# A change to a kernel

A Trainium2 kernel in raw Bass. Each change is traced through the code before it is run; then its result is given, and at the end why.

## The inputs

From the reference program:

~~~python
kernel_name = 'mk_conv_preact_d2_conv_nchw256_7bfb95'
~~~

The reference program's inputs, by name, type and shape:

~~~text
x: float32 [4, 256, 64, 64]
L0_conv_gamma: float32 [256]
L0_conv_beta: float32 [256]
L0_conv_w_qkv: float32 [384, 256]
L0_conv_w_out: float32 [256, 128]
L0_conv_b_out: float32 [256]
L1_conv_w_off: float32 [18, 256, 3, 3]
L1_conv_b_off: float32 [18]
L1_conv_w: float32 [256, 256, 3, 3]
L1_conv_b: float32 [256]
L1_conv_gn_w: float32 [256]
L1_conv_gn_b: float32 [256]
~~~

## The kernel

This version passes the check below. Parts that the changes do not touch are left out, as marked.

~~~python
import concourse.bass as bass
from concourse import mybir
from contextlib import ExitStack
F32 = mybir.dt.float32
F16 = mybir.dt.float16
I32 = mybir.dt.int32
U32 = mybir.dt.uint32
RMAX = bass.bass_isa.ReduceOp.max
ACT = mybir.ActivationFunctionType
ALU = mybir.AluOpType
AX = mybir.AxisListType
B, C, H, W = 4, 256, 64, 64
P = 128
CC = C // P
N = H * W
NC = 512
CHUNKS = N // NC
HEADS, DH = 4, 32
HID = HEADS * DH
SCALE = DH ** -0.5
JT = N // P
K, TAPS = 3, 9
HP, WP = H + 2, W + 2
EPS = 1e-5
GROUP = C // 32
TILES = N // P
LEAD = WP + 1
PTILES = HP * WP // P
PGROUPS = [4] * (PTILES // 4) + [PTILES % 4]
OFFS = 2 * TAPS
CT = NC // P
SUBS = 2
STEPS = SUBS * TAPS
ST = CT // SUBS
MAX_UNITS = CT * HEADS * CHUNKS
LIFT = 2.0 ** 11
ONE = 2.0 ** 15
ROWS = 3 * DH + 3
RING = 3
SUMG = 2
NCORN = 6
NEG_AT = JT - HEADS
SLOTS = STEPS + 2
FROM = 2
SLOT_OF = {FROM + v * (JT - 2 - FROM) // SLOTS: v for v in range(SLOTS)}
def max_plan(conv):
    plan, left = [0] * JT, MAX_UNITS
    for jt in range(FROM, NEG_AT):
        plan[jt] = min(left, (5 if jt in SLOT_OF else 5) if conv else 5)
        left -= plan[jt]
    assert left == 0
    return plan
def build(nc, x, gamma, beta, wqkvT, woutT, bout, woffT, boff, wcT, bconv, gnw, gnb,
          ident_c, gmean_c, all_c, base_c, out):
    xv = x.rearrange("b (cc p) h w -> b p cc (h w)", p=P)
    ov = out.rearrange("b (cc p) h w -> b p cc (h w)", p=P)
    qkp = nc.dram_tensor("qk_parts", (2, 2, HID, N), F16).ap()
    x1s = nc.dram_tensor("x1_scratch", (B, P, CC, N), F32).ap()
    ys = nc.dram_tensor("y_scratch", (P, CC, N), F32).ap()
    tab = nc.dram_tensor("corner_table", (LEAD + HP * WP, 4 * C), F32).ap()
    ctx = ExitStack()
    with ctx:
        def sb(name, shape, dt=F32):
            return ctx.enter_context(nc.sbuf_tensor(name, shape, dt))
        ident = sb("ident", [P, P])
        identh = sb("identh", [P, P], F16)
        gmean = sb("gmean", [P, P])
        allmean = sb("allmean", [P, P])
        ones = sb("ones", [P, DH])
        base = sb("base", [P, TILES, OFFS])
        wqkv = sb("wqkv", [P, CC, 3 * HID])
        wout = sb("wout", [P, C])
        woff = sb("woff", [P, CC * TAPS, DH])
        wc = sb("wc", [P, CC * TAPS, C])
        vecs = sb("vecs", [P, 6, CC])
        v_gamma, v_beta, v_bout, v_bconv, v_gnw, v_gnb = (vecs[:, i, :] for i in range(6))
        v_boff = sb("v_boff", [P, 1])
        kk = sb("kk", [P, HP * WP * CC * 2], F16)
        kst = kk[:, 0:HEADS * N].rearrange("p (h j) -> p h j", h=HEADS)
        qkf = kk[:, 0:2 * 2 * N].bitcast(F32).rearrange("p (w n) -> p w n", w=2)
        h1 = kk[:, :].bitcast(F32).rearrange("p (cc y x) -> p cc y x", cc=CC, x=WP)
# ... lines 82 to 84 left out
        quarter = [wide[:, i * HEADS * NC:(i + 1) * HEADS * NC] for i in range(4)]
        vsb = sb("vsb", [P, JT, HID])
        qn = sb("qn", [P, HEADS, NC], F16)
        qc = sb("qc", [P, HEADS, NC], F16)
        pflat = [sb(f"probs{i}", [P, HEADS * NC])[:, :] for i in range(2)] + [quarter[0]]
        probs = [t.rearrange("p (h n) -> p h n", h=HEADS) for t in pflat]
        psums = [t.rearrange("p (h n) -> p h n", h=HEADS) for t in quarter[1:3]]
        parts = [sb(f"parts{i}", [P, 2, NC], F16) for i in range(4)]
# ... lines 93 to 122 left out
        ps = ctx.enter_context(nc.psum_tensor("ps", [P, 8, NC], F32))
        banks = [ps[:, i, :] for i in range(8)]
        S, MX = banks[0:2], banks[2:4]
        PV, SUM, VT, Y = banks[4:8]
        WIDE = [ps[:, 2 * i:2 * i + 2, :].rearrange("p b n -> p (b n)") for i in range(3)]
        VB = banks[6:8]
        sems = []
        def sem(name):
            s = ctx.enter_context(nc.semaphore(name))
            sems.append(s)
            return s
# ... lines 134 to 147 left out
        mx_full, mx_read, neg_ready = sem("mx_full"), sem("mx_read"), sem("neg_ready")
        s_full, exp_done, p_used = (sem(n) for n in ("s_full", "exp_done", "p_used"))
        attn_ready, proj_full, x1_ready = sem("attn_ready"), sem("proj_full"), sem("x1_ready")
        idx_ready, w_ready, blend_chain = sem("idx_ready"), sem("w_ready"), sem("blend_chain")
        sum_used, offT_read = sem("sum_used"), sem("offT_read")
        gathered = [sem(f"gathered{i}") for i in range(NCORN)]
        p_added, first_corner = sem("p_added"), sem("first_corner")
        blended, vt_full, vt_sb, conv_done, y_ready = (
            sem(n) for n in ("blended", "vt_full", "vt_sb", "conv_done", "y_ready"))
# ... lines 157 to 161 left out
        def clear():
            nc.gpsimd.dma_reset(range(gathered[0].num, gathered[-1].num + 1))
            nc.gpsimd.sem_clear(range(sems[0].num, sems[-1].num + 1))
            nc.all_engine_barrier()
        def linker(dve):
            n = [0]
            def link(ins):
                n[0] += 1
                ins.then_inc(chain, 1)
                dve.wait_ge(chain, n[0])
            return link
        def dve_moments(link, stats):
            for c in range(CC):
                link(nc.vector.bn_aggr(mv[:, c, :], stats[:, c, :, :].rearrange("p a s -> p (a s)")))
            link(nc.vector.tensor_tensor(mom[:, 1, :], mv[:, :, 0], mv[:, :, 0], ALU.mult))
            link(nc.vector.tensor_tensor(mom[:, 1, :], mom[:, 1, :], mv[:, :, 1], ALU.add))
            nc.vector.tensor_copy(mom[:, 0, :], mv[:, :, 0]).then_inc(mom_ready, 1)
        def pe_group_means(pe, n):
            pe.wait_ge(mom_ready, n)
            nc.tensor.matmul(VT[:, 0:2 * CC], gmean[:, :], mom[:, :, :].rearrange("p s c -> p (s c)"),
                             start=True, stop=True).then_inc(grp_ready, 1)
        def act_root(act, n):
            act.wait_ge(root_in, n)
            nc.scalar.activation(sm[:, 1, :], sm[:, 0, :], ACT.Sqrt).then_inc(root_out, 1)
        def dve_rsqrt(dve, link, out_ap, n):
            dve.wait_ge(root_out, n)
            link(nc.vector.reciprocal(sm[:, 2, :], sm[:, 1, :]))
            link(nc.vector.tensor_tensor(sm[:, 3, :], sm[:, 2, :], sm[:, 2, :], ALU.mult))
            link(nc.vector.tensor_tensor(sm[:, 3, :], sm[:, 3, :], sm[:, 0, :], ALU.mult))
            link(nc.vector.tensor_scalar(sm[:, 3, :], sm[:, 3, :], -0.5, 1.5, ALU.mult, ALU.add))
            link(nc.vector.tensor_tensor(out_ap, sm[:, 3, :], sm[:, 2, :], ALU.mult))
        def dve_group_var(dve, link, n):
            dve.wait_ge(grp_ready, n)
            link(nc.vector.tensor_copy(gm[:, :, :].rearrange("p s c -> p (s c)"), VT[:, 0:2 * CC]))
            link(nc.vector.tensor_tensor(sm[:, 4, :], gm[:, 0, :], gm[:, 0, :], ALU.mult))
            link(nc.vector.tensor_tensor(sm[:, 5, :], gm[:, 1, :], sm[:, 4, :], ALU.subtract))
            nc.vector.tensor_scalar(sm[:, 0, :], sm[:, 5, :], EPS, None, ALU.add).then_inc(root_in, 1)
        def dve_affine(link, dst, rate, weight, bias, done):
            if weight is not None:
                link(nc.vector.tensor_tensor(dst[:, 0, :], rate, weight, ALU.mult))
            link(nc.vector.tensor_tensor(sm[:, 7, :], gm[:, 0, :], dst[:, 0, :], ALU.mult))
            if bias is None:
                nc.vector.tensor_scalar(dst[:, 1, :], sm[:, 7, :], -1.0, None, ALU.mult).then_inc(done, 1)
            else:
                nc.vector.tensor_tensor(dst[:, 1, :], bias, sm[:, 7, :], ALU.subtract).then_inc(done, 1)
        with nc.Block() as block:
            @block.sync
            def _(sp):
                loads = [(ident[:, :], ident_c), (gmean[:, :], gmean_c), (allmean[:, :], all_c),
                         (base[:, :, :], base_c), (wqkv[:, :, :], wqkvT), (wout[:, :], woutT),
                         (wc[:, :, :], wcT)]
                loads += [(vecs[:, i, :], v) for i, v in enumerate((gamma, beta, bout, bconv, gnw, gnb))]
                for dst, src in loads:
                    sp.dma_start(dst, src).then_inc(loaded, 16)
                sp.wait_ge(ones_set, 3)
                sp.dma_start(woff[:, :, 0:OFFS], woffT).then_inc(loaded, 16)
                for t in range(4):
                    sp.dma_start(v_boff[DH * t:DH * t + OFFS, :], boff).then_inc(loaded, 16)
                n = 16 * (len(loads) + 5)
                sp.wait_ge(ring_zero, 1)
                rows = LEAD + HP * WP - PTILES * P
                sp.dma_start(tab[PTILES * P:LEAD + HP * WP, :], corners[0][0:rows, :]).then_inc(stored[0], 16)
                sp.dma_start(tab[0:LEAD, :], corners[0][0:LEAD, :]).then_inc(stored[0], 16)
                sp.wait_ge(stored[0], 32)
                sp.wait_ge(loaded, n)
            @block.gpsimd
            def _(pool):
                nc.gpsimd.memset(ones[:, :], 1.0).then_inc(ones_set, 1)
                nc.gpsimd.memset(woff[:, :, :], 0.0).then_inc(ones_set, 1)
                nc.gpsimd.memset(v_boff[:, :], 0.0).then_inc(ones_set, 1)
                nc.gpsimd.memset(corners[0][:, :], 0.0).then_inc(ring_zero, 1)
            @block.vector
            def _(dve):
                dve.wait_ge(loaded, 16 * 18)
                nc.vector.tensor_copy(identh[:, :], ident[:, :]).then_inc(chain, 1)
        clear()
        def load_q(sp, n):
            cols = bass.ds(n * NC, NC)
            for r, part in enumerate((0, 0, 1)):
                sp.dma_start(qn[DH * r:DH * (r + 1), :, :],
                             qkp[0, part, :, cols].rearrange("(h c) j -> c h j", h=HEADS)).then_inc(q_loaded, 16)
        def pe_max(pe, u, MX=MX):
            t, h, j = u // (HEADS * CHUNKS), u // CHUNKS % HEADS, u % CHUNKS
            if u >= len(MX):
                pe.wait_ge(mx_read, u - len(MX) + 1)
            nc.tensor.matmul(MX[u % len(MX)], qn[0:3 * DH, h, t * P:(t + 1) * P], kst[0:3 * DH, h, j * NC:(j + 1) * NC],
                             start=True, stop=True).then_inc(mx_full, 1)
        def dve_max(dve, u, MX=MX):
            dve.wait_ge(mx_full, u + 1)
            nc.vector.reduce_max(mx[:, u // CHUNKS, u % CHUNKS:u % CHUNKS + 1], MX[u % len(MX)],
                                 AX.X).then_inc(mx_read, 1)
        def dve_neg(dve, link, units, per_row):
            dve.wait_ge(mx_read, units)
            link(nc.vector.reduce_max(neg[:, :], mx[:, :, 0:per_row], AX.X))
            link(nc.vector.tensor_scalar(neg[:, :], neg[:, :], -1.0 / ONE, None, ALU.mult))
            link(nc.vector.tensor_copy(negp[:, :, 0], neg[:, :]))
            link(nc.vector.tensor_tensor(neg2[:, :], neg[:, :], negp[:, :, 0], ALU.subtract))
            link(nc.vector.tensor_copy(negp[:, :, 1], neg2[:, :]))
            nc.vector.tensor_tensor(negp[:, :, 2], neg2[:, :], negp[:, :, 1], ALU.subtract).then_inc(neg_ready, 1)
        def pe_neg(pe, h, units):
            if h == 0:
                pe.wait_ge(neg_ready, 1)
            if h >= 2:
                pe.wait_ge(mx_read, units + h - 1)
            for t in range(CT):
                ins = nc.tensor.matmul(MX[h % 2][3 * DH:ROWS, t * P:(t + 1) * P], negp[:, t * HEADS + h, :],
                                       identh[:, :], start=True, stop=True, tile_position=(0, 3 * DH))
            ins.then_inc(mx_full, 1)
        def dve_neg_rows(dve, h, units):
            dve.wait_ge(mx_full, units + h + 1)
            nc.vector.tensor_copy(qn[3 * DH:ROWS, h, :], MX[h % 2][3 * DH:ROWS, :]).then_inc(mx_read, 1)
        def dve_take_q(dve):
            nc.vector.tensor_copy(qc[0:ROWS, :, :], qn[0:ROWS, :, :])
        PAIRS = CHUNKS // 2
        PUNITS = CT * HEADS * PAIRS
        VUNITS = JT // 4
        def first_max(b, fb):
            with nc.Block() as block:
                @block.sync
                def _(sp):
                    if fb is not None:
                        finish_loads(sp, fb)
                @block.tensor
                def _(pe):
                    if fb is not None:
                        pe_group_means(pe, 1)
                    if b is not None:
                        for u in range(PUNITS):
                            th, j = divmod(u, PAIRS)
                            t, h = divmod(th, HEADS)
                            if u >= 3:
                                pe.wait_ge(mx_read, u - 2)
                            for i in range(2):
                                cols = slice((2 * j + i) * NC, (2 * j + i + 1) * NC)
                                ins = nc.tensor.matmul(WIDE[u % 3][:, i * NC:(i + 1) * NC],
                                                       qn[0:3 * DH, h, t * P:(t + 1) * P], kst[0:3 * DH, h, cols],
                                                       start=True, stop=True)
                            ins.then_inc(mx_full, 1)
                        for h in range(HEADS):
                            pe_neg(pe, h, PUNITS)
                @block.scalar
                def _(act):
                    if fb is not None:
                        act_root(act, 1)
                        act.wait_ge(aff_ready, 1)
                        for i in range(CHUNKS):
                            finish_act(act, i)
                @block.vector
                def _(dve):
                    link = linker(dve)
                    if fb is not None:
                        dve_moments(link, st)
                        dve_group_var(dve, link, 1)
                        dve_rsqrt(dve, link, sm[:, 6, :], 1)
                        dve_affine(link, aff, sm[:, 6, :], v_gnw, v_gnb, aff_ready)
                    if b is not None:
                        for u in range(PUNITS):
                            dve.wait_ge(mx_full, u + 1)
                            nc.vector.reduce_max(mx[:, u // PAIRS, u % PAIRS:u % PAIRS + 1], WIDE[u % 3], AX.X)\
                                .then_inc(mx_read, 1)
                            if fb is not None and u % 8 == 7:
                                finish_dve(dve, u // 8)
                        dve_neg(dve, link, PUNITS, PAIRS)
                        for h in range(HEADS):
                            dve_neg_rows(dve, h, PUNITS)
                        dve.wait_ge(mx_read, PUNITS + HEADS)
                        dve_take_q(dve)
                    else:
                        for n in range(CHUNKS):
                            finish_dve(dve, n)
            clear()
        fbufs = [t.rearrange("p (a c n) -> p a c n", a=2, c=CC) for t in pflat[0:2]]
        def finish_loads(sp, b):
            def load(n):
                if n >= 2:
                    sp.wait_ge(stored[n % 2], 16 * (n // 2))
                cols = slice(n * NC, (n + 1) * NC)
                sp.dma_start(fbufs[n % 2][:, 0, :, :], ys[:, :, cols]).then_inc(in_loaded[n % 2], 16)
                sp.dma_start(fbufs[n % 2][:, 1, :, :], x1s[b, :, :, cols]).then_inc(in_loaded[n % 2], 16)
            load(0)
            for n in range(CHUNKS):
                if n + 1 < CHUNKS:
                    load(n + 1)
                sp.wait_ge(out_ready[n % 2], CC * (n // 2 + 1))
                sp.dma_start(ov[b, :, :, n * NC:(n + 1) * NC], fbufs[n % 2][:, 0, :, :]).then_inc(stored[n % 2], 16)
            for i in range(2):
                sp.wait_ge(stored[i], 16 * CHUNKS // 2)
        def finish_act(act, n):
            act.wait_ge(in_loaded[n % 2], 32 * (n // 2 + 1))
            for c in range(CC):
                nc.scalar.activation(fbufs[n % 2][:, 1, c, :], fbufs[n % 2][:, 1, c, :], ACT.Identity,
                                     bias=aff[:, 1, c:c + 1]).then_inc(norm_act, 1)
        def finish_dve(dve, n):
            dve.wait_ge(norm_act, CC * (n + 1))
            for c in range(CC):
                y = fbufs[n % 2][:, 0, c, :]
                nc.vector.scalar_tensor_tensor(y, y, aff[:, 0, c:c + 1], fbufs[n % 2][:, 1, c, :],
                                               ALU.mult, ALU.add).then_inc(out_ready[n % 2], 1)
        def chunk(b, ic, attn, prev, nxt, conv):
            plan = max_plan(conv) if nxt else [0] * JT
            slot = SLOT_OF if conv else {}
            mx_banks = MX if conv else MX + [VT, Y]
            with nc.Block() as block:
                @block.sync
                def _(sp):
                    if prev:
                        sp.dma_start(xr[:, :, :], xv[b, :, :, bass.ds(ic * NC - NC, NC)]).then_inc(loaded, 16)
                    if nxt:
                        load_q(sp, ic + 1)
                    if prev:
                        sp.wait_ge(x1_ready, CC)
                        sp.dma_start(x1s[b, :, :, bass.ds(ic * NC - NC, NC)], xr[:, :, :]).then_inc(stored[0], 16)
                    if conv:
                        for s in range(SUBS):
                            sp.wait_ge(y_ready, CC * (s + 1))
                            sp.dma_start(ys[:, :, bass.ds(ic * NC + s * ST * P, ST * P)], yc[s][:, :, :])\
                                .then_inc(stored[1], 16)
                    if prev:
                        sp.wait_ge(stored[0], 16)
                    if nxt:
                        sp.wait_ge(q_loaded, 16 * 3)
                    if conv:
                        sp.wait_ge(stored[1], 16 * SUBS)
                @block.gpsimd
                def _(pool):
                    if conv:
                        nc.gpsimd.tensor_copy(idxc[:, :], widx[:, :, :].rearrange("p t k -> p (t k)")
                                              [:, bass.ds(ic * CT * TAPS, CT * TAPS)]).then_inc(idx_ready, 1)
                        pool.wait_ge(idx_ready, 1)
                    def gather(s):
                        for i in range(ST):
                            u = s * ST + i
                            col = (s // TAPS * ST + i) * TAPS + s % TAPS
                            if u >= NCORN:
                                pool.wait_ge(blended, u - NCORN + 1)
                            nc.gpsimd.indirect_dma_start(
                                corners[u % NCORN][:, :], None, tab,
                                bass.IndirectOffsetOnAxis(ap=idxc[:, col:col + 1].bitcast(U32), axis=0))\
                                .then_inc(gathered[u % NCORN], 16)
                    ahead = NCORN // ST
                    if conv:
                        for s in range(ahead):
                            gather(s)
                    for jt in range(JT):
                        g, r = divmod(jt, SUMG)
                        if attn and r and jt < JT - SUMG:
                            n = g * (SUMG - 1) + r - 1
                            pool.wait_ge(exp_done, HEADS * (jt + 1))
                            if r == 1 and g >= 2:
                                pool.wait_ge(sum_used, g - 1)
                            if r > 1:
                                pool.wait_ge(p_added, n)
                            left = probs[(jt - 1) % RING] if r == 1 else psums[g % 2]
                            nc.gpsimd.tensor_tensor(psums[g % 2], left, probs[jt % RING], ALU.add).then_inc(p_added, 1)
                        v = slot.get(jt)
                        if v is not None and v + ahead < STEPS:
                            gather(v + ahead)
                    if conv:
                        for i in range(NCORN):
                            pool.wait_ge(gathered[i], 16 * (ST * STEPS // NCORN))
                @block.scalar
                def _(act):
                    if conv:
                        act.wait_ge(w_ready, 1)
                    def first(s):
                        if s >= 3:
                            act.wait_ge(vt_full, s - 2)
                        for i in range(ST):
                            u = s * ST + i
                            col = (s // TAPS * ST + i) * TAPS + s % TAPS
                            act.wait_ge(gathered[u % NCORN], 16 * (u // NCORN + 1))
                            nc.scalar.activation(vpix[s % 3][:, i, :], corners[u % NCORN][:, 0:C], ACT.Copy,
                                                 scale=wcur[:, 0, col:col + 1]).then_inc(first_corner, 1)
                    def evacuate(s):
                        act.wait_ge(vt_full, s + 1)
                        if s >= 2:
                            act.wait_ge(conv_done, s - 1)
                        nc.scalar.activation(vT[s % 2][:, :, :].rearrange("p c n -> p (c n)"), VT,
                                             ACT.Copy).then_inc(vt_sb, 1)
                    def finish(sub):
                        act.wait_ge(conv_done, TAPS * (sub + 1))
                        for o in range(CC):
                            nc.scalar.activation(yc[sub][:, o, :], Y[:, o * ST * P:(o + 1) * ST * P], ACT.Identity,
                                                 bias=v_bconv[:, o:o + 1]).then_inc(y_ready, 1)
                    for jt in range(JT):
                        v = slot.get(jt)
                        for h in range(HEADS):
                            if attn:
                                u = jt * HEADS + h
                                if h == 0 and jt >= RING:
                                    g, r = divmod(jt - RING, SUMG)
                                    act.wait_ge(p_used, jt - RING + 1)
                                    act.wait_ge(p_added, g * (SUMG - 1) + max(1, r))
                                act.wait_ge(s_full, u + 1)
                                nc.scalar.activation(probs[jt % RING][:, h, :], S[u % 2], ACT.Exp,
                                                     scale=escale[:, :]).then_inc(exp_done, 1)
                            if h == 1 and v is not None:
                                if v == 0:
                                    first(0)
                                if v + 1 < STEPS:
                                    first(v + 1)
                        if v is not None:
                            if 1 <= v <= STEPS:
                                evacuate(v - 1)
                            if v == TAPS + 1:
                                finish(0)
                        if conv and jt == JT - 1:
                            finish(1)
                    if attn:
                        act.wait_ge(sum_used, JT // SUMG + 1)
                        nc.scalar.activation(rsum[:, :], SUM, ACT.Copy).then_inc(attn_ready, 1)
                @block.vector
                def _(dve):
                    link = linker(dve)
                    if conv:
                        nc.vector.tensor_copy(wcur[:, :, :], wall[:, :, :, :].rearrange("p q t k -> p q (t k)")
                                              [:, :, bass.ds(ic * CT * TAPS, CT * TAPS)]).then_inc(w_ready, 1)
                        dve.wait_ge(w_ready, 1)
                    if prev:
                        link(nc.vector.reciprocal(rsum[:, :], rsum[:, :]))
                        nc.vector.tensor_tensor(an[:, :], an[:, :], rsum[:, :], ALU.mult).then_inc(norm_dve, 1)
                    def project():
                        dve.wait_ge(loaded, 16)
                        for o in range(CC):
                            dve.wait_ge(proj_full, o + 1)
                            nc.vector.scalar_tensor_tensor(xr[:, o, :], (VT, Y)[o], v_bout[:, o:o + 1], xr[:, o, :],
                                                           ALU.add, ALU.add).then_inc(x1_ready, 1)
                        for o in range(CC):
                            dve.wait_ge(x1_ready, o + 1)
                            nc.vector.bn_stats(st1[:, o, bass.ds(ic - 1, 1), :].rearrange("p a s -> p (a s)"),
                                               xr[:, o, :])
                    def y_stats(sub):
                        dve.wait_ge(y_ready, CC * (sub + 1))
                        for o in range(CC):
                            nc.vector.bn_stats(st[:, o, bass.ds(ic * SUBS + sub, 1), :].rearrange("p a s -> p (a s)"),
                                               yc[sub][:, o, :])
                    def blend(s, q):
                        for i in range(ST):
                            u = s * ST + i
                            col = (s // TAPS * ST + i) * TAPS + s % TAPS
                            v = vpix[s % 3][:, i, :]
                            if q == 1:
                                dve.wait_ge(gathered[u % NCORN], 16 * (u // NCORN + 1))
                                dve.wait_ge(first_corner, u + 1)
                            else:
                                dve.wait_ge(blend_chain, (s * 2 + q - 2) * ST + i + 1)
                            nc.vector.scalar_tensor_tensor(v, corners[u % NCORN][:, q * C:(q + 1) * C],
                                                           wcur[:, q, col:col + 1], v, ALU.mult, ALU.add)\
                                .then_inc(blended if q == 3 else blend_chain, 1)
                    unit = 0
                    for jt in range(JT):
                        v = slot.get(jt)
                        step = v if v is not None and v < STEPS else None
                        for n in range(max(plan[jt], 3)):
                            if n < plan[jt]:
                                dve_max(dve, unit, mx_banks)
                                unit += 1
                            if step is not None and n < 3:
                                blend(step, n + 1)
                        if prev and jt == FROM - 1:
                            project()
                        if v == TAPS + 2:
                            y_stats(0)
                        if conv and jt == JT - 1:
                            y_stats(1)
                        if nxt and jt == NEG_AT - 1:
                            dve_neg(dve, link, MAX_UNITS, CHUNKS)
                        if nxt and jt >= NEG_AT:
                            dve_neg_rows(dve, jt - NEG_AT, MAX_UNITS)
                    if nxt:
                        dve.wait_ge(mx_read, MAX_UNITS + HEADS)
                        dve.wait_ge(q_loaded, 16 * 3)
                        dve.wait_ge(s_full, JT * HEADS)
                        dve_take_q(dve)
                    if attn:
                        dve.wait_ge(p_used, JT)
                        nc.vector.tensor_copy(an[:, :], PV).then_inc(attn_ready, 1)
                @block.tensor
                def _(pe):
                    def turn(s):
                        pe.wait_ge(blended, ST * (s + 1))
                        if s:
                            pe.wait_ge(vt_sb, s)
                        elif prev:
                            pe.wait_ge(x1_ready, 1)
                        for c in range(CC):
                            for i in range(ST):
                                ins = nc.tensor.transpose(VT[:, (c * ST + i) * P:(c * ST + i + 1) * P],
                                                          vpix[s % 3][:, i, c * P:(c + 1) * P], ident[:, :])
                        ins.then_inc(vt_full, 1)
                    def convolve(s, c):
                        sub, tap = divmod(s, TAPS)
                        if c == 0:
                            pe.wait_ge(vt_sb, s + 1)
                            if tap == 0 and sub:
                                pe.wait_ge(y_ready, CC * sub)
                            if s == 0 and prev:
                                pe.wait_ge(x1_ready, CC)
                        for o in range(CC):
                            ins = nc.tensor.matmul(Y[:, o * ST * P:(o + 1) * ST * P],
                                                   wc[:, c * TAPS + tap, o * P:(o + 1) * P], vT[s % 2][:, c, :],
                                                   start=tap == 0 and c == 0 and o == 0,
                                                   stop=tap == TAPS - 1 and c == CC - 1, skip_group_check=True)
                        if c == CC - 1:
                            ins.then_inc(conv_done, 1)
                    def scores(jt, h):
                        u = jt * HEADS + h
                        if u >= 2:
                            pe.wait_ge(exp_done, u - 1)
                        nc.tensor.matmul(S[u % 2], kst[0:ROWS, h, jt * P:(jt + 1) * P], qc[0:ROWS, h, :], start=True,
                                         stop=True).then_inc(s_full, 1)
                    def weigh(jt):
                        pe.wait_ge(exp_done, HEADS * (jt + 1))
                        for h in range(HEADS):
                            band = slice(h * DH, (h + 1) * DH)
                            ins = nc.tensor.matmul(PV[band, :], vsb[:, jt, band], probs[jt % RING][:, h, :],
                                                   start=jt == 0, stop=jt == JT - 1, tile_position=(0, h * DH),
                                                   skip_group_check=True)
                        ins.then_inc(p_used, 1)
                    def sum_keys(added, start, stop):
                        for h in range(HEADS):
                            ins = nc.tensor.matmul(SUM[h * DH:(h + 1) * DH, :], ones[:, :], added[:, h, :],
                                                   start=start, stop=stop, tile_position=(0, h * DH),
                                                   skip_group_check=True)
                        ins.then_inc(sum_used, 1)
                    def add_up(g):
                        pe.wait_ge(p_added, (SUMG - 1) * (g + 1))
                        sum_keys(psums[g % 2], g == 0, False)
                    unit = 0
                    for jt in range(JT):
                        if nxt and jt == FROM:
                            pe.wait_ge(q_loaded, 16 * 3)
                            if prev and not conv:
                                pe.wait_ge(x1_ready, CC)
                        units = list(range(unit, unit + plan[jt]))
                        unit += plan[jt]
                        v = slot.get(jt)
                        def maxima(m=1):
                            for _ in range(m):
                                if units:
                                    pe_max(pe, units.pop(0), mx_banks)
                        if attn:
                            scores(jt, 0)
                        maxima()
                        if v is not None and v >= 2:
                            convolve(v - 2, 0)
                        if attn:
                            scores(jt, 1)
                        maxima()
                        if attn and jt:
                            weigh(jt - 1)
                        if len(units) > 2:
                            maxima()
                        if attn:
                            scores(jt, 2)
                        maxima(1)
                        if v is not None and 1 <= v <= STEPS:
                            turn(v - 1)
                        if attn and jt > SUMG and (jt - 1) % SUMG == 0:
                            add_up((jt - 1) // SUMG - 1)
                        if attn:
                            scores(jt, 3)
                        maxima()
                        if v is not None and v >= 2:
                            convolve(v - 2, 1)
                        maxima(len(units))
                        if prev and jt == FROM - 1:
                            pe.wait_ge(norm_dve, 1)
                            for o in range(CC):
                                nc.tensor.matmul((VT, Y)[o], wout[:, o * P:(o + 1) * P], an[:, :], start=True,
                                                 stop=True).then_inc(proj_full, 1)
                        if nxt and jt >= NEG_AT:
                            pe_neg(pe, jt - NEG_AT, MAX_UNITS)
                    if attn:
                        sum_keys(probs[(JT - 2) % RING], False, False)
                        weigh(JT - 1)
                        sum_keys(probs[(JT - 1) % RING], False, True)
            clear()
        def load_k(sp, h, units):
            for i in range(4):
                sp.wait_ge(stored[i], 16 * units // 4)
            for r, part in enumerate((0, 1, 0)):
                sp.dma_start(kst[DH * r:DH * (r + 1), h:h + 2, :],
                             qkp[1, part, h * DH:(h + 2) * DH, :].rearrange("(h c) j -> c h j", h=2))\
                    .then_inc(k_loaded, 16)
        def between(pb, b):
            pre = 1 if pb is not None else 0
            with nc.Block() as block:
                @block.sync
                def _(sp):
                    if pb is not None:
                        for c in range(CC):
                            sp.dma_start(xs[:, c, :], x1s[pb, :, c, :]).then_inc(loaded, 16)
                        sp.wait_ge(norm_act, 1)
                        sp.wait_ge(norm_dve, 1)
                    if b is not None:
                        for c in range(CC):
                            sp.dma_start(xs[:, c, :], xv[b, :, c, :]).then_inc(x_loaded, 16)
                    if pb is not None:
                        for g, m in enumerate(PGROUPS):
                            sp.wait_ge(px_act, g + 1)
                            sp.wait_ge(px_dve, min(g + 1, PTILES // 4))
                            for q in range(4):
                                first = LEAD + 4 * g * P - (q // 2 * WP + q % 2)
                                dst = tab[first:first + m * P, q * C:(q + 1) * C].rearrange("(t p) c -> p t c", p=P)
                                src = corners[g % 4][:, 0:m * C].rearrange("p (t c) -> p t c", t=m)
                                sp.dma_start(dst, src).then_inc(px_stored[g % 4], 16)
                    if b is not None:
                        for i in range(2 * CHUNKS):
                            which, n = 1 - i // CHUNKS, i % CHUNKS
                            sp.wait_ge(qk_lo, i + 1)
                            sp.dma_start(qkp[which, :, :, n * NC:(n + 1) * NC].rearrange("r p n -> p r n"),
                                         parts[i % 4][:, :, :]).then_inc(stored[i % 4], 16)
                            if i == CHUNKS - 1:
                                load_k(sp, 2, CHUNKS)
                        load_k(sp, 0, 2 * CHUNKS)
                        load_q(sp, 0)
                        sp.wait_ge(k_loaded, 16 * 6)
                        sp.wait_ge(q_loaded, 16 * 3)
                        sp.wait_ge(x_loaded, 16 * CC)
                    if pb is not None:
                        for i in range(4):
                            sp.wait_ge(px_stored[i], 64 * len(PGROUPS[i::4]))
                @block.gpsimd
                def _(pool):
                    if pb is not None:
                        for c in range(CC):
                            nc.gpsimd.memset(h1[:, c, 0, :], 0.0)
                            nc.gpsimd.memset(h1[:, c, HP - 1, :], 0.0)
                            nc.gpsimd.memset(h1[:, c, 1:HP - 1, 0:1], 0.0)
                            nc.gpsimd.memset(h1[:, c, 1:HP - 1, WP - 1:WP], 0.0).then_inc(ring_zero, 1)
                    if b is not None:
                        pool.wait_ge(amax_ready, 1)
                        nc.gpsimd.partition_all_reduce(pow2[:, :], amax2[:, :], P, RMAX).then_inc(amax_all, 1)
                        for h, units in ((2, CHUNKS), (0, 2 * CHUNKS)):
                            pool.wait_ge(qk_lo, units)
                            nc.gpsimd.memset(kst[3 * DH:ROWS, h:h + 2, :], ONE).then_inc(ones_set, 1)
                @block.scalar
                def _(act):
                    if pb is not None:
                        act_root(act, 1)
                        act.wait_ge(aff_ready, 1)
                        act.wait_ge(loaded, 16 * CC)
                        nc.scalar.activation(h1[:, 0, 1:H + 1, 1:W + 1],
                                             xs[:, 0, :].rearrange("p (y x) -> p y x", x=W), ACT.Identity,
                                             bias=aff[:, 1, 0:1], scale=aff[:, 0, 0:1]).then_inc(norm_act, 1)
                        for r in range(2):
                            act.wait_ge(off_full, r + 1)
                            nc.scalar.activation(pflat[0][:, r * NC:(r + 1) * NC], S[r], ACT.Identity,
                                                 bias=v_boff[:, :]).then_inc(off_sb, 1)
                    if b is not None:
                        act_root(act, pre + 1)
                        act_root(act, pre + 2)
                        act.wait_ge(aff_ready, pre + 1)
                        nc.scalar.activation(xs[:, 0, :], xs[:, 0, :], ACT.Identity, bias=affx[:, 1, 0:1],
                                             scale=affx[:, 0, 0:1]).then_inc(norm_act, 1)
                    if pb is not None:
                        for j in range(0, PTILES // 2, 2):
                            if j >= 8:
                                act.wait_ge(px_stored[j // 2 % 4], 64 * (j // 8))
                            act.wait_ge(px_full, j + 1)
                            nc.scalar.activation(corners[j // 2 % 4][:, 0:NC], banks[4 + j % 4], ACT.Copy)\
                                .then_inc(px_act, 1)
                    if b is not None:
                        for i in range(2 * CHUNKS):
                            which, n = 1 - i // CHUNKS, i % CHUNKS
                            act.wait_ge(qk_ps, i + 1)
                            nc.scalar.activation(qkf[:, which, n * NC:(n + 1) * NC], banks[i % 4], ACT.Copy)\
                                .then_inc(qk_sb, 1)
                        def act_values(act, i):
                            act.wait_ge(v_ps, i + 1)
                            nc.scalar.activation(vsb[:, 4 * i:4 * i + 4, :].rearrange("p j c -> p (j c)"),
                                                 VB[i % 2], ACT.Copy).then_inc(v_sb, 1)
                        act.wait_ge(lift_ready, 1)
                        for i in range(2 * CHUNKS):
                            which, n = 1 - i // CHUNKS, i % CHUNKS
                            if i >= 4:
                                act.wait_ge(stored[i % 4], 16 * (i // 4))
                            act.wait_ge(qk_sb, i + 1)
                            nc.scalar.activation(parts[i % 4][:, 0, :], qkf[:, which, n * NC:(n + 1) * NC], ACT.Copy,
                                                 scale=lift[:, which:which + 1]).then_inc(qk_hi, 1)
                            if i % 2:
                                act_values(act, i // 2)
                @block.tensor
                def _(pe):
                    if pb is not None:
# ... lines 748 to 751 left out
                        for r in range(2):
                            for c in range(CC):
                                for tap in range(TAPS):
                                    ky, kx = divmod(tap, K)
                                    for t in range(4):
                                        y0 = 8 * (4 * r + t) + ky
                                        ins = nc.tensor.matmul(
                                            S[r][DH * t:DH * (t + 1), :], woff[:, c * TAPS + tap, :],
                                            h1[:, c, y0:y0 + 8, kx:kx + W], start=c == 0 and tap == 0,
                                            stop=c == CC - 1 and tap == TAPS - 1, tile_position=(0, DH * t),
                                            skip_group_check=True)
                            ins.then_inc(off_full, 1)
                    if b is not None:
                        pe_group_means(pe, pre + 1)
                    if pb is not None:
                        for r in range(2):
                            pe.wait_ge(off_sb, r + 1)
                            for q in range(4):
                                ins = nc.tensor.transpose(MX[r][:, q * P:(q + 1) * P],
                                                          pflat[0][:, r * NC + q * P:r * NC + (q + 1) * P], ident[:, :])
                            ins.then_inc(offT_full, 1)
                    if b is not None:
                        pe.wait_ge(mom_ready, pre + 2)
                        nc.tensor.matmul(VT[:, 4 * CC:5 * CC], allmean[:, :], sm[:, 9, :], start=True, stop=True)\
                            .then_inc(grp_ready, 1)
                        pe.wait_ge(root_in, pre + 2)
                    if pb is not None:
                        for j in range(PTILES // 2):
                            if j >= 4:
                                pe.wait_ge(px_dve if j % 2 else px_act, (j - 4) // 2 + 1)
                            for i in range(2):
                                for c in range(CC):
                                    e0 = (2 * j + i) * P
                                    ins = nc.tensor.transpose(
                                        banks[4 + j % 4][:, (i * CC + c) * P:(i * CC + c + 1) * P],
                                        h1flat[:, c, e0:e0 + P], ident[:, :])
                            ins.then_inc(px_full, 1)
                    if b is not None:
                        pe.wait_ge(norm_act, pre + 1)
# ... lines 791 to 794 left out
                        for i in range(2 * CHUNKS):
# ... lines 796 to 798 left out
                            for c in range(CC):
                                ins = nc.tensor.matmul(banks[i % 4], wqkv[:, c, which * HID:(which + 1) * HID],
                                                       xs[:, c, n * NC:(n + 1) * NC], start=c == 0, stop=c == CC - 1)
                            ins.then_inc(qk_ps, 1)
                        for i in range(VUNITS):
                            if i >= 2:
                                pe.wait_ge(v_sb, i - 1)
                            elif pb is not None:
                                pe.wait_ge(px_act, (PTILES // 2 + 1) // 2)
                                pe.wait_ge(px_dve, PTILES // 4)
                            for q in range(4):
                                j = 4 * i + q
                                for c in range(CC):
                                    ins = nc.tensor.matmul(VB[i % 2][:, q * P:(q + 1) * P],
                                                           xs[:, c, j * P:(j + 1) * P], wqkv[:, c, 2 * HID:3 * HID],
                                                           start=c == 0, stop=c == CC - 1)
                            ins.then_inc(v_ps, 1)
                @block.vector
                def _(dve):
# ... lines 818 to 828 left out
                    if b is not None:
                        dve.wait_ge(x_loaded, 16 * CC)
                        for c in range(CC):
                            for n in range(CHUNKS):
                                ins = nc.vector.bn_stats(st1[:, c, n, :], xs[:, c, n * NC:(n + 1) * NC])
                        link(ins)
                        dve_moments(link, st1)
                        dve_group_var(dve, link, pre + 1)
# ... lines 837 to 839 left out
                        dve.wait_ge(grp_ready, pre + 2)
                        link(nc.vector.reduce_sum(sm[:, 10, 0:1], VT[:, 4 * CC:5 * CC], AX.X))
                        link(nc.vector.tensor_scalar(sm[:, 0, 0:1], sm[:, 10, 0:1], EPS, None, ALU.add))
                        nc.vector.tensor_copy(sm[:, 0, 1:2], sm[:, 0, 0:1]).then_inc(root_in, 1)
# ... lines 844 to 862 left out
                    if b is not None:
                        for i in range(2 * CHUNKS):
                            which, n = 1 - i // CHUNKS, i % CHUNKS
                            dve.wait_ge(qk_sb, i + 1)
                            nc.vector.reduce_max(amax[:, which, n:n + 1], qkf[:, which, n * NC:(n + 1) * NC], AX.X,
                                                 apply_absolute_value=True).then_inc(amax_read, 1)
                        dve.wait_ge(amax_read, 2 * CHUNKS)
                        link(nc.vector.reduce_max(amax2[:, :], amax[:, :, :], AX.X))
                        nc.vector.tensor_scalar(amax2[:, :], amax2[:, :], 1e-30, None, ALU.max).then_inc(amax_ready, 1)
                        dve.wait_ge(amax_all, 1)
                        link(nc.vector.tensor_scalar(pow2[:, :].bitcast(I32), pow2[:, :].bitcast(I32), 0x7F800000, None,
# ... lines 874 to 888 left out
        def sample_points(link):
# ... lines 890 to 911 left out
            link(nc.vector.tensor_copy(widx[:, :, :], t0v))
        def attend(b, conv):
            chunk(b, 0, True, False, True, conv)
            with nc.Fori(1, CHUNKS - 1) as ic:
                chunk(b, ic, True, True, True, conv)
            chunk(b, CHUNKS - 1, True, True, False, conv)
            chunk(b, CHUNKS, False, True, False, False)
# ... lines 919 to 933 left out
def kernel(**inputs):
# ... lines 935 to 939 left out
    def halves(v):
        return v.reshape(CC, P).T
# ... lines 942 to 966 left out
    args = [nc.dram_tensor(f"in_{k}", v.shape, _mybir.dt.float32, kind="ExternalInput").ap() for k, v in arrays.items()]
    out = nc.dram_tensor("out_0", (B, C, H, W), _mybir.dt.float32, kind="ExternalOutput").ap()
# ... lines 969 to 972 left out
~~~

## The check

Each version is built for the chip and then run in the instruction-level simulator with its race detector on. The run must end, and the outputs must be finite and agree with the reference within bounds. A version can fail by a data race, a semaphore race, a deadlock, NaN or inf, wrong values, a read of memory that it has not written, or a refusal by the build. The simulator fills memory that was never written with NaN and refuses most reads of bytes that still belong to an earlier tile. The race detector takes semaphore waits and drains, with what follows from them, as order. Queue order serves between TensorE's matmuls and transposes, except in the row-tile case below; on another engine it does not order a compute instruction's write after an earlier compute instruction's read, whatever the distance. It also counts as data races, when nothing orders them, two engines on one PSUM bank and 32-partition quadrant, reads included; two matmuls from different row tiles of one tiling mode into one bank and quadrant; and two Pool instructions in which different Q7 cores both read or both write the same 16 partitions, the cores being counted from each operand's start partition. A wait on an engine's compute instruction covers its earlier compute instructions. Most reads of SBUF or PSUM bytes last written under another tensor's name are refused, padding included.

## Change 1, to the kernel above

~~~diff
--- before.py
+++ after.py
@@ -37,7 +37,7 @@
 ONE = 2.0 ** 15
 ROWS = 3 * DH + 3
 RING = 3
-SUMG = 2
+SUMG = 4
 NCORN = 6
 NEG_AT = JT - HEADS
 SLOTS = STEPS + 2
@@ -360,7 +360,8 @@
         def chunk(b, ic, attn, prev, nxt, conv):
             plan = max_plan(conv) if nxt else [0] * JT
             slot = SLOT_OF if conv else {}
-            mx_banks = MX if conv else MX + [VT, Y]
+            mx_banks = MX if conv else MX + [Y]
+            s_banks = [S[u % 2] if conv or u < FROM * HEADS else (S + [VT])[u % 3] for u in range(JT * HEADS)]
             with nc.Block() as block:
                 @block.sync
                 def _(sp):
@@ -451,9 +452,10 @@
                                 if h == 0 and jt >= RING:
                                     g, r = divmod(jt - RING, SUMG)
                                     act.wait_ge(p_used, jt - RING + 1)
-                                    act.wait_ge(p_added, g * (SUMG - 1) + max(1, r))
+                                    if g < JT // SUMG - 1:
+                                        act.wait_ge(p_added, g * (SUMG - 1) + max(1, r))
                                 act.wait_ge(s_full, u + 1)
-                                nc.scalar.activation(probs[jt % RING][:, h, :], S[u % 2], ACT.Exp,
+                                nc.scalar.activation(probs[jt % RING][:, h, :], s_banks[u], ACT.Exp,
                                                      scale=escale[:, :]).then_inc(exp_done, 1)
                             if h == 1 and v is not None:
                                 if v == 0:
@@ -468,7 +470,7 @@
                         if conv and jt == JT - 1:
                             finish(1)
                     if attn:
-                        act.wait_ge(sum_used, JT // SUMG + 1)
+                        act.wait_ge(sum_used, JT // SUMG - 1 + SUMG)
                         nc.scalar.activation(rsum[:, :], SUM, ACT.Copy).then_inc(attn_ready, 1)
                 @block.vector
                 def _(dve):
@@ -566,24 +568,29 @@
                             ins.then_inc(conv_done, 1)
                     def scores(jt, h):
                         u = jt * HEADS + h
-                        if u >= 2:
-                            pe.wait_ge(exp_done, u - 1)
-                        nc.tensor.matmul(S[u % 2], kst[0:ROWS, h, jt * P:(jt + 1) * P], qc[0:ROWS, h, :], start=True,
+                        earlier = max((n for n in range(u) if s_banks[n] is s_banks[u]), default=None)
+                        if earlier is not None:
+                            pe.wait_ge(exp_done, earlier + 1)
+                        elif u and prev:
+                            pe.wait_ge(x1_ready, 1)
+                        nc.tensor.matmul(s_banks[u], kst[0:ROWS, h, jt * P:(jt + 1) * P], qc[0:ROWS, h, :], start=True,
                                          stop=True).then_inc(s_full, 1)
+                    def sum_keys(added, start, stop):
+                        for h in range(HEADS):
+                            ins = nc.tensor.matmul(SUM[h * DH:(h + 1) * DH, :], ones[:, :], added[:, h, :],
+                                                   start=start, stop=stop, tile_position=(0, h * DH),
+                                                   skip_group_check=True)
+                        ins.then_inc(sum_used, 1)
                     def weigh(jt):
                         pe.wait_ge(exp_done, HEADS * (jt + 1))
+                        if jt >= JT - SUMG:
+                            sum_keys(probs[jt % RING], False, jt == JT - 1)
                         for h in range(HEADS):
                             band = slice(h * DH, (h + 1) * DH)
                             ins = nc.tensor.matmul(PV[band, :], vsb[:, jt, band], probs[jt % RING][:, h, :],
                                                    start=jt == 0, stop=jt == JT - 1, tile_position=(0, h * DH),
                                                    skip_group_check=True)
                         ins.then_inc(p_used, 1)
-                    def sum_keys(added, start, stop):
-                        for h in range(HEADS):
-                            ins = nc.tensor.matmul(SUM[h * DH:(h + 1) * DH, :], ones[:, :], added[:, h, :],
-                                                   start=start, stop=stop, tile_position=(0, h * DH),
-                                                   skip_group_check=True)
-                        ins.then_inc(sum_used, 1)
                     def add_up(g):
                         pe.wait_ge(p_added, (SUMG - 1) * (g + 1))
                         sum_keys(psums[g % 2], g == 0, False)
@@ -633,9 +640,7 @@
                         if nxt and jt >= NEG_AT:
                             pe_neg(pe, jt - NEG_AT, MAX_UNITS)
                     if attn:
-                        sum_keys(probs[(JT - 2) % RING], False, False)
                         weigh(JT - 1)
-                        sum_keys(probs[(JT - 1) % RING], False, True)
             clear()
         def load_k(sp, h, units):
             for i in range(4):
~~~

### Trace

1. Hunks in order.
- `SUMG = 2` becomes `4`. It touches Pool's partial sums (`psums`, `probs`, `p_added`), the `add_up` cadence, and counts on `sum_used`.
- `mx_banks` without conv drops VT and becomes banks 2, 3 and 7. A new list `s_banks` has 128 entries: banks 0 and 1, with VT (bank 6) added without conv from u = 8.
- Act's `p_added` wait is now under `g < JT // SUMG - 1`. Its Exp reads `s_banks[u]`.
- Act's last `sum_used` wait is 7 + 4 = 11.
- `scores` finds its wait from `s_banks`, with a new branch on `x1_ready`. `sum_keys` moves up, and `weigh` calls it for the last four tiles.
- The two trailing `sum_keys` calls go.

2. Pool with SUMG = 4, JT = 32. The guard `r and jt < JT - SUMG` gives tiles 1, 2, 3, 5, 6, 7, ... 25, 26, 27, which is 21 adds. For jt = 1, n = 0 and `left` is probs[0]. For jt = 2, n = 1, it waits `p_added` 1, and `left` is psums[0]. For jt = 3, n = 2. For jt = 13, g = 3 and r = 1, so it waits `sum_used` 2, which is `add_up(1)`, the last reader of psums[1]. For jt = 27, n = 20. Each read of a partial sum has its `p_added` wait, and each Exp write has `exp_done` 4(jt+1). The partial sums are ordered.

3. Is a probs buffer overwritten before Pool has read it? Act at jt waits for tile jt−3. For jt = 3: g, r = 0, 0, wait `p_added` 1, the add of tiles 0 and 1. For jt = 6: r = 3, wait 3. For jt = 7: tile 4, g = 1, r = 0, wait 4, the add at tile 5. For jt = 30: tile 27, wait 21, the total. For jt = 31: tile 28 has g = 7, where the guard drops the wait. Tile 28 has no Pool reader, because Pool stops at jt < 28. Its readers are `sum_keys` and the PV matmuls in `weigh(28)`. `act.wait_ge(p_used, jt - RING + 1)` = 29 covers both, since `p_used` sits on the last PV matmul and the Trainium skill's tensor engine page says that matmuls complete in program order. Closed.

4. The `add_up` calls: `jt > SUMG and (jt - 1) % SUMG == 0` gives jt = 5, 9, ... 29, groups 0 to 6, with waits 3, 6, ... 21. Only g = 0 has `start`. `weigh(28)` runs at jt = 29, before `add_up(6)`, and merely accumulates. Tiles 28 to 31 add four `sum_used`, so the total is 11, as Act waits. Pool's highest wait is 5 (g = 6), met by `add_up(4)`. `stop` comes at tile 31, which is the last SUM matmul. All 32 tiles are summed once.

5. Can the conv gathers on Pool now block an add that PE needs? `SLOT_OF` puts v = 0..19 at jt 2, 3, 4, 6, 7, 9, ... 28. At jt = 5, PE's `add_up(0)` waits for tile 3's add, which Pool issues after `gather(3)` from slot jt = 2. That gather waits `blended` 1 and 2, the blends of step 0 at DVE jt = 2, which rest on `first(0)` from Act at jt = 2. None of these needs PE beyond jt = 5. At jt = 9, tile 7's add follows `gather(6)` from jt = 6, which needs the blend of step 3, and `first(3)` was issued at slot jt = 4. No cycle here.

6. Max banks without conv: `pe_max` with three banks waits `mx_read` u − 2, and `dve_max` takes the same list. `pe_neg` takes banks 2 and 3 after `neg_ready`, which follows all 128 readings. Before its first use of Y with prev, PE has `pe.wait_ge(x1_ready, CC)` at jt = FROM, so the projection in Y has been read. Consistent.

7. `s_banks` without conv: u = 8 has 8 % 3 = 2, so VT; u = 9 takes S[0], last used at u = 6, and waits `exp_done` 7; u = 10 takes S[1], waits 8; u = 11 takes VT, waits 9. The `is` test works, since the list elements are the same objects. For u = 8 `earlier` is None, and with prev the wait on `x1_ready` 1 guards the projection in VT. That serves its purpose.

8. Does any other u have no earlier user of its bank? Yes. u = 0 takes S[0]; `elif u and prev` is false there. u = 1 takes S[1], and the only n is 0, with S[0], a different object, so `earlier` is None. Then `elif u and prev:` is true whenever prev is true, with conv or without. `pe.wait_ge(x1_ready, 1)` is therefore emitted inside `scores(0, 1)`, at jt = 0.

9. Who raises `x1_ready`? Only `project()` on DVE: `dve.wait_ge(proj_full, o + 1)`, then the `scalar_tensor_tensor` with `.then_inc(x1_ready, 1)`. `proj_full` is raised by PE's wout matmuls under `if prev and jt == FROM - 1`, at the end of iteration jt = 1, behind `scores(0, 1)` in the same PE stream. So PE waits for DVE, and DVE waits for PE matmuls that lie behind the wait. Can a leftover value satisfy it? Every chunk ends with `clear()`, which clears all semaphores from `sems[0]` to `sems[-1]`, so `x1_ready` starts at 0. Sync and Act do not raise it. Nothing breaks the cycle.

10. Which calls meet it? `chunk(b, 0, True, False, True, conv)` has prev False and runs through. The `nc.Fori(1, CHUNKS - 1)` body has attn and prev True, so its first trip, ic = 1, stops at jt = 0 with one Exp done. The order of batches around `attend` lies in lines left out, but every `attend` has this body.

11. Before that, chunk 0 shows no fault: its first use of VT at u = 8 follows the barrier in `clear()`, and steps 2 to 7 order the rest.

12. Weighing: the sums, counts and ring waits agree. The `x1_ready` branch, meant for the first score in VT, is also taken by u = 1, and the wait can never be met on any schedule. The forecast is a hang in the first chunk with prev, PE and DVE waiting on each other.

Verdict before the run: it deadlocks (chance of passing: 3 in 100).

### Result

The version deadlocked.

~~~text
DeadlockException: Deadlock detected!
simulate(): machine quiescent with 56 timeline(s) still parked — deadlock:
  core 0 I-2461: parked on SemWait { wait: SyncWait { sync_type: semaphore, id: 139, ant_name: Some("x1_ready"), wait_mode: sem_ge_imm, wait_value: Some(2), wait_reg: None }, receive_overhead_ns: 0 }
  core 0 I-2467: parked on SemWait { wait: SyncWait { sync_type: semaphore, id: 135, ant_name: Some("exp_done"), wait_mode: sem_ge_imm, wait_value: Some(8), wait_reg: None }, receive_overhead_ns: 35 }
  core 0 I-2532: parked on SemWait { wait: SyncWait { sync_type: semaphore, id: 134, ant_name: Some("s_full"), wait_mode: sem_ge_imm, wait_value: Some(2), wait_reg: None }, receive_overhead_ns: 8 }
[cut]
~~~

## Trying a fix

Steps 8 and 9 found it. In the cut message, Sync waits for `x1_ready` 2, Act for `s_full` 2 and Pool for `exp_done` 8; PE's line is missing. The `x1_ready` branch must apply only to a bank that the projection wrote: VT.

~~~diff
--- before.py
+++ after.py
@@ -572,5 +572,5 @@
                         if earlier is not None:
                             pe.wait_ge(exp_done, earlier + 1)
-                        elif u and prev:
+                        elif s_banks[u] is VT and prev:
                             pe.wait_ge(x1_ready, 1)
                         nc.tensor.matmul(s_banks[u], kst[0:ROWS, h, jt * P:(jt + 1) * P], qc[0:ROWS, h, :], start=True,
~~~

Score u = 1 now issues without a wait, so PE reaches the projection. The branch remains for u = 8 without conv, where `project()` at jt = 1 can raise `x1_ready`, also in the last attention chunk, which has no `nxt` wait. S[1] needs no guard after the barrier. The risk is a fault that the hang hid in later ring waits, conv gathers or the third score bank, though their printed counts agree. Chance of passing: 90 in 100.

The patched version passed the check.

The run confirms that the guard limited to `VT` cures the deadlock, and that no second fault lay behind it in the simulator; the patched version was not run on a chip. The third score bank, the sums of four and the order they need all stay. Without conv and with `nxt`, the wait at u = 8 adds no order, since PE has already waited for `x1_ready` `CC` at jt = `FROM`. Nothing of the change is given up.

## Why change 1 failed

The rule comes from the code: one engine's stream runs in order, so a wait that only a later instruction of that stream can lead to is never met. Before the change `scores` had no `x1_ready` wait; PE's waits on that semaphore came at jt = `FROM` or later, behind the projection.

On a chip, not run, the same waits would hang: the Trainium skill's page on hangs names an unsatisfiable set of semaphore waits as a usual cause.

The trace in hindsight. Steps 8 and 9 decided it. The recount agrees: 21 adds, `sum_used` 7 + 4 = 11, u = 8 in VT, 128 readings of maxima. Step 10 left the order of batches open, since it lies in left-out lines; every `attend` holds the same body, so the outcome did not depend on it. The patched version passes with the sums, ring waits and bank lists of steps 2 to 7 unchanged, which settles them for the simulator.

To carry over. When a bank list is changed and a first-use branch guards a new bank, list every index that takes that branch, and check for each that the awaited increment does not depend on instructions later in the same engine's stream.
